# A change to a kernel

A Trainium2 kernel in raw Bass. Each change is traced through the code before it is run; then its result is given, and at the end why.

## The inputs

The reference program's inputs, by name, type and shape:

~~~text
L0_attn_x: float32 [4, 1024, 256]
L0_attn_Wqkvg: float32 [1024, 256]
L0_attn_bqkvg: float32 [1024]
L0_attn_wave_frequency: float32 [16]
L0_attn_wave_damping: float32 [16]
L0_attn_wave_phase: float32 [16]
L0_attn_field_coupling: float32 [16, 16]
L0_attn_Wout: float32 [256, 256]
L0_attn_bout: float32 [256]
L0_ffn_w_gate: float32 [704, 256]
L0_ffn_w_up: float32 [704, 256]
L0_ffn_w_down: float32 [256, 704]
L1_attn_w_qkv: float32 [256, 768]
L1_attn_w_out: float32 [256, 256]
L1_attn_b_out: float32 [256]
L1_ffn_Wr: float32 [256, 8]
L1_ffn_Wg: float32 [8, 256, 512]
L1_ffn_Wu: float32 [8, 256, 512]
L1_ffn_Wd: float32 [8, 512, 256]
L1_ffn_Sg: float32 [256, 512]
L1_ffn_Su: float32 [256, 512]
L1_ffn_Sd: float32 [512, 256]
~~~

## The kernel

This version passes the check below. Parts that the changes do not touch are left out, as marked.

~~~python
import concourse.bass as bass
from concourse import mybir
from contextlib import ExitStack
F32 = mybir.dt.float32
F32R = mybir.dt.float32r
BF16 = mybir.dt.bfloat16
U32, U16 = mybir.dt.uint32, mybir.dt.uint16
ALU = mybir.AluOpType
ACT = mybir.ActivationFunctionType
AX = mybir.AxisListType
P = 128
B, N, D = 4, 1024, 256
T = B * N
NT = T // P
TB = N // P
KD = D // P
NCH = T // 512
CH = 512
HEADS, G = 16, 512
HD = D // HEADS
LAST = G - 2
EPS = 1e-5
SCALE = D ** -0.5
TWO_PI = 6.2831850
ROUND = 12582912.0
C_ID, C_IOTA, C_CAUSAL, C_CHAN = 0, 128, 640, 896
C_HALF = 912
C_EPS = 920
C_TRI, C_ONE, C_DOWN = 928, 1056, 1184
C_END = 1192
FF = 704
FFP = 768
FT = FFP // P
E = 8
EH = 512
EW = 2 * KD * EH + EH // P * D
SLOT = 2 * EW
EARLY = 6
NE = 2 * NT + E - 1
PLACE = (0, 1, 6, 7, 4, 5, 2, 3)
NP = NT // 2
BLK = 16
BELOW_ONE = 1 - 2.0 ** -24
def wait(eng, sem, n):
    if not isinstance(n, int) or n > 0:
        eng.wait_ge(sem, n)
def live(u, first, end):
    return not isinstance(u, int) or first <= u < end
def halves(c, h):
    return c // 2 * 3 + h if isinstance(c, int) else (c - h) + (c - h) // 2 + h
def build(nc, cst, xT, x, wqkvgT, wave_cols, bias_cols, coupling_rows, woutT, bout, wgu_rows, wd_rows, wqk_T, wo_rows, bo, wr, experts, out, last=4):
    ctx = ExitStack()
    with ctx:
        place = {"at": 0, "top": 0}
        def sb(name, shape, dt=F32):
            size = 4
            for s in shape[1:]:
                size *= s
            t = nc.alloc_sbuf_tensor_at(name, shape, dt, offset=base + place["at"])
            place["at"] += (size + 31) // 32 * 32
            place["top"] = max(place["top"], place["at"])
            return t
        def sem(name):
            return ctx.enter_context(nc.semaphore(name))
        arena = ctx.enter_context(nc.sbuf_tensor("arena", [P, 206 * 1024 // 4], F32))
        base = nc.sbuf_base - 206 * 1024
        PS = ctx.enter_context(nc.psum_tensor("PS", [P, 8, 512], F32))
        X = sb("X", [P, NT, D])
        C = sb("C", [P, C_END])
        ident = C[:, C_ID:C_ID + P]
        st6 = sb("st6", [P, 8, 6])
        mv = sb("mv", [P, 8, 2])
        rstd = sb("rstd", [P, 8])
        zrow = sb("zrow", [P, D])
        kept = place["at"]
        XS = nc.dram_tensor("tokens_by_expert", [NE * P, D], F32).ap()
        YS = nc.dram_tensor("expert_outputs", [NE * P, D], F32).ap()
# ... lines 78 to 85 left out
        QG = sb("QG", [P, KD, 2, N])
        DEP = sb("DEP", [P, KD, CH])
# ... lines 88 to 103 left out
        woraw = sb("woraw", [P, KD, D])
        print("wave attention ends at", place["at"])
        place["at"] = kept
        WGh, WGl = sb("WGh", [P, 2 * KD, FFP], F32R), sb("WGl", [P, 2 * KD, FFP], F32R)
        WDh, WDl = sb("WDh", [P, FT, D], F32R), sb("WDl", [P, FT, D], F32R)
        wrow = sb("wrow", [P, 3, 2 * FFP])
        wsc, winv = sb("wsc", [P, 2 * FFP // BLK]), sb("winv", [P, 2 * FFP // BLK])
        wq1, wq2 = sb("wq1", [P, 2 * FFP]), sb("wq2", [P, 2 * FFP], BF16)
        bx, bm, bsc = sb("bx", [P, 2, 2 * D]), sb("bm", [P, 2, 2 * D], BF16), sb("bsc", [P, 2, 2 * D // BLK])
        hx, hm, hsc = sb("hx", [P, 2, 2 * FF]), sb("hm", [P, 2, 2 * FF], BF16), sb("hsc", [P, 2, 2 * FF // BLK])
        binv, hinv = sb("binv", [P, 2 * D // BLK]), sb("hinv", [P, 2 * FF // BLK])
        bq, hq = sb("bq", [P, 2 * D]), sb("hq", [P, 2, 2, FFP])
        bxh, bxl = sb("bxh", [P, 2, 2, KD, P], F32R), sb("bxl", [P, 2, 2, KD, P], F32R)
        hs, hu, hv = (sb(n, [P, 2, FF]) for n in ("hs", "hu", "hv"))
        hth, htl = sb("hth", [P, 2, FT, P], F32R), sb("htl", [P, 2, FT, P], F32R)
        bmv, brs, bnm = sb("bmv", [P, 2, 2, 2]), sb("brs", [P, 2, 2]), sb("bnm", [P, 2, 2])
        print("feed-forward ends at", place["at"])
        (ld_b, wq_a, wq_b, wt, wt_hi, wt_lo, xq_a, xq_b, xt, xt_hi, xt_lo, gu, silu, hmul, hq_a, hq_b, ht, ht_hi, ht_lo,
         down, b_sum, b_mv, b_rs, b_ln, up_, hv_used) = (sem("b_" + n) for n in (
            "ld", "wq_a", "wq_b", "wt", "wt_hi", "wt_lo", "xq_a", "xq_b", "xt", "xt_hi", "xt_lo", "gu", "silu", "hmul",
            "hq_a", "hq_b", "ht", "ht_hi", "ht_lo", "down", "sum", "mv", "rs", "ln", "up", "hv_used"))
        place["at"] = kept
        cw = sb("cw", [P, 3, KD, D])
        cwh, cwl = sb("cwh", [P, 3, KD, D], F32R), sb("cwl", [P, 3, KD, D], F32R)
        QKh, QKl = sb("QKh", [P, 2, KD, D], F32R), sb("QKl", [P, 2, KD, D], F32R)
        ob2 = sb("ob2", [P, D])
        XTh, XTl = sb("XTh", [P, 2, KD, P + CH], F32R), sb("XTl", [P, 2, KD, P + CH], F32R)
        YTh, YTl = sb("YTh", [P, 2, KD, CH], F32R), sb("YTl", [P, 2, KD, CH], F32R)
        Zh, Zl = sb("Zh", [P, 2, 5, D], F32R), sb("Zl", [P, 2, 5, D], F32R)
        xc = sb("xc", [P, 2, 4, D])
        c_xc = sem("c_xc")
        sc = sb("sc", [P, 4, D])
        sneg, ssum, sinv = (sb(n, [P, 4]) for n in ("sneg", "ssum", "sinv"))
        PTh, PTl = sb("PTh", [P, 4, D], F32R), sb("PTl", [P, 4, D], F32R)
        print("windowed attention ends at", place["at"])
# ... lines 139 to 148 left out
        gate = sb("gate", [P, 2, NT])
        of_tile = sb("of_tile", [P, NE + 1], mybir.dt.int32)
        cum_tiles = sb("cum_tiles", [P, E], mybir.dt.int32)
        heh, hel = sb("heh", [P, 2, 4, P], F32R), sb("hel", [P, 2, 4, P], F32R)
        xe = sb("xe", [P, 2, D])
        ye = sb("ye", [P, 2, D])
        print("experts end at", place["at"])
        place["at"] = kept
        dxc = sb("dxc", [P, 2, 4, D])
        DTh, DTl = sb("DTh", [P, 2, KD, CH], F32R), sb("DTl", [P, 2, KD, CH], F32R)
        Hh, Hl = sb("Hh", [P, 4, CH], F32R), sb("Hl", [P, 4, CH], F32R)
        gs, hb = sb("gs", [P, 2, EH]), sb("hb", [P, 2, EH])
        xeh, xel = sb("xeh", [P, 2, KD, P], F32R), sb("xel", [P, 2, KD, P], F32R)
        slot_at = place["at"]
        EWs = sb("EWs", [P, 2 * SLOT], F32R)
# ... lines 164 to 176 left out
        SH = sb("SH", [P, 4 * EARLY, D])
# ... lines 178 to 206 left out
        def _(sp):
# ... lines 208 to 224 left out
            if last >= 2:
                sp.wait_ge(ln_done, B)
                for i in range(2):
                    sp.dma_start(wrow[:, i], wgu_rows[:, i]).then_inc(ld_b, 16)
                sp.dma_start(wrow[:, 2], wd_rows).then_inc(ld_b, 16)
            if last >= 3:
                sp.wait_ge(b_ln, NT // 2)
                sp.dma_start(cw[:, 0:2], wqk_T).then_inc(c_ld, 16)
                sp.dma_start(cw[:, 2], wo_rows).then_inc(c_ld, 16)
                sp.dma_start(ob2[:], bo.partition_broadcast(P)).then_inc(c_ld, 16)
            if last >= 4:
                sp.dma_start(raw[:, 1], experts[E]).then_inc(d_raw, 16)
                sp.dma_start(wrr[:], wr).then_inc(d_ld, 16)
                sp.dma_start(raw[:, 0], experts[0]).then_inc(d_raws[0], 16)
                sp.wait_ge(d_shi, 1)
# ... lines 240 to 265 left out
        def _(act):
# ... lines 267 to 351 left out
            def x_high(u, par):
                act.wait_ge(xt, u + 1)
                wait(act, gu, 2 * (u - 1))
                act.activation(bxh[:, par].rearrange("p t k c -> p (t k c)"), PS[:, 4], ACT.Copy).then_inc(xt_hi, 1)
            def gate_up(t, i):
                act.wait_ge(gu, t + 1)
                wait(act, hmul, t - 1)
                act.activation(hs[:, i].rearrange("p (a c) -> p a c", a=2), PS[:, 0:2, 0:FF // 2], ACT.Silu).then_inc(silu, 1)
                act.activation(hu[:, i].rearrange("p (a c) -> p a c", a=2), PS[:, 2:4, 0:FF // 2], ACT.Copy).then_inc(up_, 1)
            def h_high(t, i):
                act.wait_ge(ht, t + 1)
                wait(act, down, t - 1)
                act.activation(hth[:, i].rearrange("p a c -> p (a c)"),
                               PS[:, 5:7].rearrange("p a c -> p (a c)")[:, 0:FFP], ACT.Copy).then_inc(ht_hi, 1)
            def normalise(v, par):
                act.wait_ge(b_rs, v + 1)
                for i in range(2):
                    last_ = act.activation(X[:, 2 * v + i], X[:, 2 * v + i], ACT.Identity, scale=brs[:, par, i:i + 1], bias=bnm[:, par, i:i + 1])
                last_.then_inc(b_ln, 1)
            def step(u, par):
                if live(u, 3, NP + 3):
                    h_high(2 * u - 5, 1)
                if live(u, 4, NP + 4):
                    normalise(u - 4, par)
                if live(u, 0, NP):
                    gate_up(2 * u, 0)
                if live(u, -1, NP - 1):
                    x_high(u + 1, 1 - par)
                if live(u, 2, NP + 2):
                    h_high(2 * u - 4, 0)
                if live(u, 0, NP):
                    gate_up(2 * u + 1, 1)
            for u in range(-1, 4):
                step(u, u % 2)
            with act.Fori(2, NP // 2 - 1) as r:
                step(2 * r, 0)
                step(2 * r + 1, 1)
            for u in range(NP - 2, NP + 4):
                step(u, u % 2)
            if last < 3:
                return
            act.wait_ge(b_ln, NT // 2)
            act.preload_act_table(ACT.Exp)
            act.wait_ge(c_ld, 48)
            act.activation(cwh[:].rearrange("p a k c -> p (a k c)"), cw[:].rearrange("p a k c -> p (a k c)"), ACT.Copy).then_inc(c_whi, 1)
            for j in range(2):
                act.wait_ge(c_wp, j + 1)
                act.activation(QKh[:, j].rearrange("p k c -> p (k c)"), PS[:, j], ACT.Copy, scale=(SCALE, 1.0)[j]).then_inc(c_whi2, 1)
            def prepare(c, h):
                act.wait_ge(c_xt, c + 1)
                act.activation(XTh[:, h, :, P:], PS[:, 0:2], ACT.Copy).then_inc(c_xhi, 1)
                if h == 1:
                    act.activation(XTh[:, 1, :, 0:P], XTh[:, 0, :, CH:].bitcast(F32), ACT.Copy).then_inc(c_xhi, 1)
                act.wait_ge(c_y, c + 1)
                act.activation(YTh[:, h], PS[:, 2:4], ACT.Copy).then_inc(c_yhi, 1)
                act.wait_ge(c_z, c + 1)
                act.activation(Zh[:, h, 1:].rearrange("p (a t) d -> p a (t d)", a=2), PS[:, 0:2], ACT.Copy).then_inc(c_zhi, 1)
                if h == 1:
                    act.activation(Zh[:, 1, 0], Zh[:, 0, 4].bitcast(F32), ACT.Copy).then_inc(c_zhi, 1)
            def attend(c, h):
                for w in range(4):
                    if w % 2 == 0:
                        act.wait_ge(c_max, 2 * c + w // 2 + 1)
                    act.activation(sc[:, w], sc[:, w], ACT.Exp, bias=sneg[:, w:w + 1], accum_out=ssum[:, w:w + 1]).then_inc(c_exp, 1)
                for w in range(2):
                    act.wait_ge(c_pt, 2 * c + w + 1)
                    wait(act, c_pv, 2 * c)
                    act.activation(PTh[:, 2 * w:2 * w + 2].rearrange("p a c -> p (a c)"), PS[:, 6 + w], ACT.Copy).then_inc(c_phi, 1)
            prepare(0, 0)
            with act.Fori(0, B - 1) as b:
                prepare(2 * b + 1, 1)
                attend(2 * b, 0)
                prepare(2 * b + 2, 0)
                attend(2 * b + 1, 1)
            if last >= 4:
                act.wait_ge(d_raw, 16)
                act.activation(SWh[:], raw[:, 1], ACT.Copy).then_inc(d_shi, 1)
                act.wait_ge(d_ld, 16)
                act.activation(wrh[:], wrr[:], ACT.Copy).then_inc(d_shi, 1)
            prepare(NCH - 1, 1)
            attend(NCH - 2, 0)
            attend(NCH - 1, 1)
            if last < 4:
                return
            def x_high(n, h, bank):
                act.wait_ge(d_xt, n + 1)
                act.activation(DTh[:, h], PS[:, bank:bank + 2], ACT.Copy).then_inc(d_xhi, 1)
# ... lines 439 to 513 left out
        def _(pool):
# ... lines 515 to 592 left out
            def step(u, par):
                if live(u, -1, NP - 1):
                    x_grid(u + 1, 1 - par)
                if live(u, 2, NP + 2):
                    h_grid(u - 2, par)
                if live(u, 0, NP):
                    hidden(u)
                if live(u, 3, NP + 3):
                    deviation(u - 3, 1 - par)
# ... lines 602 to 607 left out
                step(u, u % 2)
            if last < 3:
                return
            pool.wait_ge(b_ln, NT // 2)
            pool.memset(XTh[:, 0, :, 0:P].bitcast(F32), 0.0)
            pool.memset(XTl[:, 0, :, 0:P].bitcast(F32), 0.0).then_inc(c_bias, 1)
            pool.wait_ge(c_ld, 48)
            def bias2(c, h):
                wait(pool, c_xt, c - 1 if h else c)
                rows = X[:, bass.ds(4 * c, 4)]
                pool.tensor_tensor(xc[:, h], rows, zrow[:, :].unsqueeze(1).to_broadcast([P, 4, D]), ALU.add).then_inc(c_xc, 1)
                pool.drain()
                pool.tensor_tensor(rows, rows, ob2[:, :].unsqueeze(1).to_broadcast([P, 4, D]), ALU.add).then_inc(c_bias, 1)
            def deviation2(c):
                pool.wait_ge(c_mv, c + 1)
                pool.tensor_tensor(rstd[:, 0:4], mv[:, 0:4, 1], C[:, C_EPS:C_EPS + 4], ALU.add)
                pool.drain()
                pool.tensor_tensor(rstd[:, 0:4], rstd[:, 0:4], C[:, C_HALF:C_HALF + 4], ALU.pow).then_inc(c_rs, 1)
            bias2(0, 0)
            with pool.Fori(0, B - 1) as b:
                for h in range(2):
                    bias2(2 * b + h + 1, 1 - h)
                    deviation2(2 * b + h)
            bias2(NCH - 1, 1)
            deviation2(NCH - 2)
            deviation2(NCH - 1)
            if last < 4:
                return
            def split_expert(e):
# ... lines 637 to 687 left out
        def _(dve):
# ... lines 689 to 904 left out
            def x_low(u, par):
                dve.wait_ge(xt_hi, u + 1)
                dve.tensor_tensor(bxl[:, par].rearrange("p t k c -> p (t k c)"), PS[:, 4],
                                  bxh[:, par].rearrange("p t k c -> p (t k c)").bitcast(F32), ALU.subtract).then_inc(xt_lo, 1)
# ... lines 909 to 912 left out
            def residual(v):
                wait(dve, b_rs, v - 1)
                dve.wait_ge(down, 2 * v + 2)
                rows = X[:, bass.ds(2 * v, 2)]
                dve.tensor_tensor(rows, PS[:, 7].rearrange("p (t d) -> p t d", d=D), rows, ALU.add).then_inc(b_sum, 1)
            def statistics(v, par):
                dve.drain()
                for i in range(2):
                    dve.bn_stats(st6[:, i], X[:, 2 * v + i])
                dve.drain()
                for i in range(2):
                    last_ = dve.bn_aggr(bmv[:, par, i], st6[:, i])
                last_.then_inc(b_mv, 1)
# ... lines 926 to 947 left out
                    to_grid(*grid)
                if live(u, 3, NP + 3):
                    statistics(u - 3, 1 - par)
            for u in range(-2, 4):
                step(u, u % 2)
            with dve.Fori(2, NP // 2 - 1) as r:
                step(2 * r, 0)
                step(2 * r + 1, 1)
            for u in range(NP - 2, NP + 3):
                step(u, u % 2)
            if last < 3:
                return
            dve.wait_ge(b_ln, NP)
            dve.wait_ge(c_whi, 1)
            dve.tensor_tensor(cwl[:].rearrange("p a k c -> p (a k c)"), cw[:].rearrange("p a k c -> p (a k c)"),
                              cwh[:].rearrange("p a k c -> p (a k c)").bitcast(F32), ALU.subtract).then_inc(c_wlo, 1)
            for j in range(2):
                dve.wait_ge(c_whi2, j + 1)
                dve.scalar_tensor_tensor(QKl[:, j].rearrange("p k c -> p (k c)"), PS[:, j], (SCALE, 1.0)[j],
                                         QKh[:, j].rearrange("p k c -> p (k c)").bitcast(F32), ALU.mult, ALU.subtract).then_inc(c_wlo2, 1)
            def prepare(c, h):
                dve.wait_ge(c_xhi, halves(c, h) + 1)
                dve.tensor_tensor(XTl[:, h, :, P:], PS[:, 0:2], XTh[:, h, :, P:].bitcast(F32), ALU.subtract).then_inc(c_xlo, 1)
                if h == 1:
                    dve.tensor_copy(XTl[:, 1, :, 0:P], XTl[:, 0, :, CH:].bitcast(F32)).then_inc(c_xlo, 1)
                dve.wait_ge(c_yhi, c + 1)
                dve.tensor_tensor(YTl[:, h], PS[:, 2:4], YTh[:, h].bitcast(F32), ALU.subtract).then_inc(c_ylo, 1)
                dve.wait_ge(c_zhi, halves(c, h) + 1)
                dve.tensor_tensor(Zl[:, h, 1:].rearrange("p (a t) d -> p a (t d)", a=2), PS[:, 0:2],
                                  Zh[:, h, 1:].rearrange("p (a t) d -> p a (t d)", a=2).bitcast(F32), ALU.subtract).then_inc(c_zlo, 1)
                if h == 1:
                    dve.tensor_copy(Zl[:, 1, 0], Zl[:, 0, 4].bitcast(F32)).then_inc(c_zlo, 1)
            def attend(c, h):
                for w in range(2):
                    dve.wait_ge(c_sim, 2 * c + w + 1)
                    if w == 0:
                        wait(dve, c_pt, 2 * c)
                    dve.tensor_tensor(sc[:, 2 * w:2 * w + 2], PS[:, 4 + w].rearrange("p (a c) -> p a c", a=2),
                                      C[:, C_CAUSAL:C_CAUSAL + 2 * P].unsqueeze(1).to_broadcast([P, 2, 2 * P]), ALU.add)
                    dve.drain()
                    dve.tensor_reduce(sneg[:, 2 * w:2 * w + 2], sc[:, 2 * w:2 * w + 2], AX.X, ALU.max, negate=True).then_inc(c_max, 1)
                dve.wait_ge(c_exp, 4 * c + 4)
                dve.reciprocal(sinv[:], ssum[:])
                for w in range(2):
                    dve.wait_ge(c_phi, 2 * c + w + 1)
                    dve.tensor_tensor(PTl[:, 2 * w:2 * w + 2].rearrange("p a c -> p (a c)"), PS[:, 6 + w],
                                      PTh[:, 2 * w:2 * w + 2].rearrange("p a c -> p (a c)").bitcast(F32), ALU.subtract).then_inc(c_plo, 1)
                dve.wait_ge(c_bias, c + 2)
                for w in range(4):
                    if w % 2 == 0:
                        dve.wait_ge(c_pv, 2 * c + w // 2 + 1)
                    dve.scalar_tensor_tensor(X[:, 4 * c + w], PS[:, 4 + w // 2, (w % 2) * D:(w % 2 + 1) * D], sinv[:, w:w + 1],
                                             X[:, 4 * c + w], ALU.mult, ALU.add).then_inc(c_res, 1)
                dve.drain()
                for i in range(4):
                    dve.bn_stats(st6[:, i], X[:, 4 * c + i])
                dve.drain()
                for i in range(4):
                    last_ = dve.bn_aggr(mv[:, i], st6[:, i])
                last_.then_inc(c_mv, 1)
                dve.wait_ge(c_rs, c + 1)
                for i in range(4):
                    last_ = dve.tensor_scalar(X[:, 4 * c + i], X[:, 4 * c + i], mv[:, i, 0:1], rstd[:, i:i + 1],
                                              ALU.subtract, ALU.mult)
                last_.then_inc(c_ln, 1)
            prepare(0, 0)
            with dve.Fori(0, B - 1) as b:
                prepare(2 * b + 1, 1)
                attend(2 * b, 0)
                prepare(2 * b + 2, 0)
                attend(2 * b + 1, 1)
            if last >= 4:
                dve.wait_ge(d_shi, 2)
                dve.tensor_tensor(SWl[:], raw[:, 1], SWh[:].bitcast(F32), ALU.subtract).then_inc(d_slo, 1)
                dve.tensor_tensor(wrl[:], wrr[:], wrh[:].bitcast(F32), ALU.subtract).then_inc(d_slo, 1)
            prepare(NCH - 1, 1)
            attend(NCH - 2, 0)
            attend(NCH - 1, 1)
            if last < 4:
                return
            def copy_rows(n, c, h):
                wait(dve, d_xt, n - 1)
                dve.tensor_copy(dxc[:, h], X[:, bass.ds(4 * c, 4)]).then_inc(d_xc, 1)
            def x_low(n, h, bank):
                dve.wait_ge(d_xhi, n + 1)
                dve.tensor_tensor(DTl[:, h], PS[:, bank:bank + 2], DTh[:, h].bitcast(F32), ALU.subtract).then_inc(d_xlo, 1)
# ... lines 1034 to 1208 left out
        def _(pe):
            def three(out_, wh, wl, vh, vl, first, last_):
                pe.matmul(out_, wh, vh, start=first, stop=False)
                pe.matmul(out_, wh, vl, start=False, stop=False)
                return pe.matmul(out_, wl, vh, start=False, stop=last_)
# ... lines 1214 to 1282 left out
            def x_transpose(u):
                pe.wait_ge(xq_b, u + 1)
                wait(pe, xt_lo, u)
                for j in range(2 * KD):
                    t = pe.transpose(PS[:, 4, j * P:(j + 1) * P], bq[:, j * P:(j + 1) * P], ident)
                t.then_inc(xt, 1)
# ... lines 1289 to 1311 left out
            def step(u, par):
                if live(u, 0, NP):
                    gate_up(u, par, 0)
                if live(u, -1, NP - 1):
                    x_transpose(u + 1)
                if live(u, 3, NP + 3):
                    down_(u - 3, 1)
                if live(u, 2, NP + 2):
                    h_transpose(u - 2, par, 0)
                if live(u, 0, NP):
                    gate_up(u, par, 1)
                if live(u, 2, NP + 2):
                    down_(u - 2, 0)
                    h_transpose(u - 2, par, 1)
            for u in range(-1, 4):
                step(u, u % 2)
            with pe.Fori(2, NP // 2 - 1) as r:
                step(2 * r, 0)
                step(2 * r + 1, 1)
            for u in range(NP - 2, NP + 3):
                step(u, u % 2)
            if last < 3:
                return
            pe.wait_ge(c_wlo, 1)
            pe.wait_ge(b_sum, NP)
            for j in range(2):
                for m in range(KD):
                    for k in range(KD):
                        a = 0 if j == 0 else 1
                        r = 1 if j == 0 else 2
                        mm = three(PS[:, j, m * D:(m + 1) * D], cwh[:, a, k, m * P:(m + 1) * P], cwl[:, a, k, m * P:(m + 1) * P],
                                   cwh[:, r, k], cwl[:, r, k], k == 0, k == KD - 1)
                mm.then_inc(c_wp, 1)
            pe.wait_ge(c_wlo2, 2)
            pe.wait_ge(b_ln, NT // 2)
            pe.wait_ge(c_bias, 1)
            def prepare(c, h):
                pe.wait_ge(c_xc, c + 1)
                wait(pe, c_zlo, halves(c, h))
                for k in range(KD):
                    for w in range(4):
                        t = pe.transpose(PS[:, k, w * P:(w + 1) * P], xc[:, h, w, k * P:(k + 1) * P], ident)
                t.then_inc(c_xt, 1)
                pe.wait_ge(c_xlo, halves(c, h) + 1)
                for m in range(KD):
                    for k in range(KD):
                        mm = three(PS[:, 2 + m], QKh[:, 0, k, m * P:(m + 1) * P], QKl[:, 0, k, m * P:(m + 1) * P],
                                   XTh[:, h, k, P:], XTl[:, h, k, P:], k == 0, k == KD - 1)
                mm.then_inc(c_y, 1)
                for w in range(4):
                    for k in range(KD):
                        at = slice(P + w * P, 2 * P + w * P)
                        mm = three(PS[:, w // 2, (w % 2) * D:(w % 2 + 1) * D], XTh[:, h, k, at], XTl[:, h, k, at],
                                   QKh[:, 1, k], QKl[:, 1, k], k == 0, k == KD - 1)
                mm.then_inc(c_z, 1)
            def attend(c, h):
                pe.wait_ge(c_ylo, c + 1)
                pe.wait_ge(c_xlo, halves(c, h) + 1 + h)
                wait(pe, c_res, 4 * c)
                for w in range(4):
                    for k in range(KD):
                        mm = three(PS[:, 4 + w // 2, (w % 2) * D:(w % 2 + 1) * D], YTh[:, h, k, w * P:(w + 1) * P], YTl[:, h, k, w * P:(w + 1) * P],
                                   XTh[:, h, k, w * P:w * P + 2 * P], XTl[:, h, k, w * P:w * P + 2 * P], k == 0, k == KD - 1)
                    if w % 2:
                        mm.then_inc(c_sim, 1)
                for w in range(4):
                    pe.wait_ge(c_exp, 4 * c + w + 1)
                    wait(pe, c_plo, 2 * c)
                    for j in range(2):
                        t = pe.transpose(PS[:, 6 + w // 2, (w % 2) * D + j * P:(w % 2) * D + (j + 1) * P], sc[:, w, j * P:(j + 1) * P], ident)
                    if w % 2:
                        t.then_inc(c_pt, 1)
                pe.wait_ge(c_zlo, halves(c, h) + 1 + h)
                for w in range(4):
                    pe.wait_ge(c_plo, 2 * c + w // 2 + 1)
                    js = (1,) if h == 0 and w == 0 else (0, 1)
                    for j in js:
                        mm = three(PS[:, 4 + w // 2, (w % 2) * D:(w % 2 + 1) * D], PTh[:, w, j * P:(j + 1) * P], PTl[:, w, j * P:(j + 1) * P],
                                   Zh[:, h, w + j], Zl[:, h, w + j], j == js[0], j == 1)
                    if w % 2:
                        mm.then_inc(c_pv, 1)
            prepare(0, 0)
            with pe.Fori(0, B - 1) as b:
                prepare(2 * b + 1, 1)
                attend(2 * b, 0)
                prepare(2 * b + 2, 0)
                attend(2 * b + 1, 1)
            prepare(NCH - 1, 1)
            attend(NCH - 2, 0)
            attend(NCH - 1, 1)
            if last < 4:
                return
            pe.wait_ge(c_res, 4 * NCH)
            def x_transpose(n, h, bank):
                pe.wait_ge(d_xc, n + 1)
                wait(pe, d_xlo, n - 1 if bank or not isinstance(n, int) else n)
                for k in range(KD):
                    for w in range(4):
                        t = pe.transpose(PS[:, bank + k, w * P:(w + 1) * P], dxc[:, h, w, k * P:(k + 1) * P], ident)
                t.then_inc(d_xt, 1)
# ... lines 1412 to 1518 left out
OUT_SHAPE = (P, NT, D)
# ... lines 1520 to 1535 left out
    def by_channel(w):
        return np.ascontiguousarray(w.reshape(-1, P, w.shape[-1]).transpose(1, 0, 2))
# ... lines 1538 to 1565 left out
def unlayout(y):
    return y.transpose(1, 0, 2).reshape(B, N, D)
def kernel(**inputs):
# ... lines 1569 to 1573 left out
    args = [nc.dram_tensor(name, a.shape, mybir.dt.from_np(a.dtype), kind="ExternalInput").ap() for name, a in arrays.items()]
    y = nc.dram_tensor("y", OUT_SHAPE, F32, kind="ExternalOutput").ap()
# ... lines 1576 to 1579 left out
~~~

## The check

Each version is built for the chip and then run in the instruction-level simulator with its race detector on. The run must end, and the outputs must be finite and agree with the reference within bounds. A version can fail by a data race, a semaphore race, a deadlock, NaN or inf, wrong values, a read of memory that it has not written, or a refusal by the build. The simulator fills memory that was never written with NaN and refuses most reads of bytes that still belong to an earlier tile. The race detector takes semaphore waits and drains, with what follows from them, as order. Queue order serves between TensorE's matmuls and transposes, except in the row-tile case below; on another engine it does not order a compute instruction's write after an earlier compute instruction's read, whatever the distance. It also counts as data races, when nothing orders them, two engines on one PSUM bank and 32-partition quadrant, reads included; two matmuls from different row tiles of one tiling mode into one bank and quadrant; and two Pool instructions in which different Q7 cores both read or both write the same 16 partitions, the cores being counted from each operand's start partition. A wait on an engine's compute instruction covers its earlier compute instructions. Most reads of SBUF or PSUM bytes last written under another tensor's name are refused, padding included.

## Change 1, to the kernel above

~~~diff
--- before.py
+++ after.py
@@ -39,6 +39,7 @@
 NE = 2 * NT + E - 1
 PLACE = (0, 1, 6, 7, 4, 5, 2, 3)
 NP = NT // 2
+TOP = 142 * 1024
 BLK = 16
 BELOW_ONE = 1 - 2.0 ** -24
 def wait(eng, sem, n):
@@ -104,34 +105,43 @@
         woraw = sb("woraw", [P, KD, D])
         print("wave attention ends at", place["at"])
         place["at"] = kept
+        place["at"] = kept + 32 * 1024
         WGh, WGl = sb("WGh", [P, 2 * KD, FFP], F32R), sb("WGl", [P, 2 * KD, FFP], F32R)
         WDh, WDl = sb("WDh", [P, FT, D], F32R), sb("WDl", [P, FT, D], F32R)
-        wrow = sb("wrow", [P, 3, 2 * FFP])
-        wsc, winv = sb("wsc", [P, 2 * FFP // BLK]), sb("winv", [P, 2 * FFP // BLK])
-        wq1, wq2 = sb("wq1", [P, 2 * FFP]), sb("wq2", [P, 2 * FFP], BF16)
         bx, bm, bsc = sb("bx", [P, 2, 2 * D]), sb("bm", [P, 2, 2 * D], BF16), sb("bsc", [P, 2, 2 * D // BLK])
         hx, hm, hsc = sb("hx", [P, 2, 2 * FF]), sb("hm", [P, 2, 2 * FF], BF16), sb("hsc", [P, 2, 2 * FF // BLK])
         binv, hinv = sb("binv", [P, 2 * D // BLK]), sb("hinv", [P, 2 * FF // BLK])
         bq, hq = sb("bq", [P, 2 * D]), sb("hq", [P, 2, 2, FFP])
         bxh, bxl = sb("bxh", [P, 2, 2, KD, P], F32R), sb("bxl", [P, 2, 2, KD, P], F32R)
+        bmv, brs, bnm = sb("bmv", [P, 2, 2, 2]), sb("brs", [P, 2, 2]), sb("bnm", [P, 2, 2])
+        print("feed-forward ends at", place["at"])
+        ffn_end = place["at"]
+        place["at"] = kept
+        wrow = sb("wrow", [P, 3, 2 * FFP])
+        wsc, winv = sb("wsc", [P, 2 * FFP // BLK]), sb("winv", [P, 2 * FFP // BLK])
+        wq1, wq2 = sb("wq1", [P, 2 * FFP]), sb("wq2", [P, 2 * FFP], BF16)
+        place["at"] = kept
         hs, hu, hv = (sb(n, [P, 2, FF]) for n in ("hs", "hu", "hv"))
         hth, htl = sb("hth", [P, 2, FT, P], F32R), sb("htl", [P, 2, FT, P], F32R)
-        bmv, brs, bnm = sb("bmv", [P, 2, 2, 2]), sb("brs", [P, 2, 2]), sb("bnm", [P, 2, 2])
-        print("feed-forward ends at", place["at"])
+        place["at"] = ffn_end
         (ld_b, wq_a, wq_b, wt, wt_hi, wt_lo, xq_a, xq_b, xt, xt_hi, xt_lo, gu, silu, hmul, hq_a, hq_b, ht, ht_hi, ht_lo,
          down, b_sum, b_mv, b_rs, b_ln, up_, hv_used) = (sem("b_" + n) for n in (
             "ld", "wq_a", "wq_b", "wt", "wt_hi", "wt_lo", "xq_a", "xq_b", "xt", "xt_hi", "xt_lo", "gu", "silu", "hmul",
             "hq_a", "hq_b", "ht", "ht_hi", "ht_lo", "down", "sum", "mv", "rs", "ln", "up", "hv_used"))
-        place["at"] = kept
+        assert place["at"] <= kept + TOP
+        place["at"] = kept + TOP
         cw = sb("cw", [P, 3, KD, D])
         cwh, cwl = sb("cwh", [P, 3, KD, D], F32R), sb("cwl", [P, 3, KD, D], F32R)
         QKh, QKl = sb("QKh", [P, 2, KD, D], F32R), sb("QKl", [P, 2, KD, D], F32R)
         ob2 = sb("ob2", [P, D])
+        print("weights of the windowed attention end at", place["at"])
+        place["at"] = kept
         XTh, XTl = sb("XTh", [P, 2, KD, P + CH], F32R), sb("XTl", [P, 2, KD, P + CH], F32R)
         YTh, YTl = sb("YTh", [P, 2, KD, CH], F32R), sb("YTl", [P, 2, KD, CH], F32R)
         Zh, Zl = sb("Zh", [P, 2, 5, D], F32R), sb("Zl", [P, 2, 5, D], F32R)
         xc = sb("xc", [P, 2, 4, D])
         c_xc = sem("c_xc")
+        cmv, crs, cnm = sb("cmv", [P, 2, 4, 2]), sb("crs", [P, 2, 4]), sb("cnm", [P, 2, 4])
         sc = sb("sc", [P, 4, D])
         sneg, ssum, sinv = (sb(n, [P, 4]) for n in ("sneg", "ssum", "sinv"))
         PTh, PTl = sb("PTh", [P, 4, D], F32R), sb("PTl", [P, 4, D], F32R)
@@ -149,15 +159,15 @@
         gate = sb("gate", [P, 2, NT])
         of_tile = sb("of_tile", [P, NE + 1], mybir.dt.int32)
         cum_tiles = sb("cum_tiles", [P, E], mybir.dt.int32)
-        heh, hel = sb("heh", [P, 2, 4, P], F32R), sb("hel", [P, 2, 4, P], F32R)
         xe = sb("xe", [P, 2, D])
         ye = sb("ye", [P, 2, D])
+        Hh, Hl = sb("Hh", [P, 4, CH], F32R), sb("Hl", [P, 4, CH], F32R)
+        gs, hb = sb("gs", [P, 2, EH]), sb("hb", [P, 2, EH])
+        heh, hel = sb("heh", [P, 2, 4, P], F32R), sb("hel", [P, 2, 4, P], F32R)
         print("experts end at", place["at"])
         place["at"] = kept
         dxc = sb("dxc", [P, 2, 4, D])
         DTh, DTl = sb("DTh", [P, 2, KD, CH], F32R), sb("DTl", [P, 2, KD, CH], F32R)
-        Hh, Hl = sb("Hh", [P, 4, CH], F32R), sb("Hl", [P, 4, CH], F32R)
-        gs, hb = sb("gs", [P, 2, EH]), sb("hb", [P, 2, EH])
         xeh, xel = sb("xeh", [P, 2, KD, P], F32R), sb("xel", [P, 2, KD, P], F32R)
         slot_at = place["at"]
         EWs = sb("EWs", [P, 2 * SLOT], F32R)
@@ -228,11 +238,11 @@
                     sp.dma_start(wrow[:, i], wgu_rows[:, i]).then_inc(ld_b, 16)
                 sp.dma_start(wrow[:, 2], wd_rows).then_inc(ld_b, 16)
             if last >= 3:
-                sp.wait_ge(b_ln, NT // 2)
                 sp.dma_start(cw[:, 0:2], wqk_T).then_inc(c_ld, 16)
                 sp.dma_start(cw[:, 2], wo_rows).then_inc(c_ld, 16)
                 sp.dma_start(ob2[:], bo.partition_broadcast(P)).then_inc(c_ld, 16)
             if last >= 4:
+                sp.wait_ge(b_ln, NP)
                 sp.dma_start(raw[:, 1], experts[E]).then_inc(d_raw, 16)
                 sp.dma_start(wrr[:], wr).then_inc(d_ld, 16)
                 sp.dma_start(raw[:, 0], experts[0]).then_inc(d_raws[0], 16)
@@ -381,6 +391,11 @@
                     h_high(2 * u - 4, 0)
                 if live(u, 0, NP):
                     gate_up(2 * u + 1, 1)
+            act.wait_ge(c_ld, 48)
+            act.activation(cwh[:].rearrange("p a k c -> p (a k c)"), cw[:].rearrange("p a k c -> p (a k c)"), ACT.Copy).then_inc(c_whi, 1)
+            for j in range(2):
+                act.wait_ge(c_wp, j + 1)
+                act.activation(QKh[:, j].rearrange("p k c -> p (k c)"), PS[:, j], ACT.Copy, scale=(SCALE, 1.0)[j]).then_inc(c_whi2, 1)
             for u in range(-1, 4):
                 step(u, u % 2)
             with act.Fori(2, NP // 2 - 1) as r:
@@ -390,47 +405,63 @@
                 step(u, u % 2)
             if last < 3:
                 return
-            act.wait_ge(b_ln, NT // 2)
             act.preload_act_table(ACT.Exp)
-            act.wait_ge(c_ld, 48)
-            act.activation(cwh[:].rearrange("p a k c -> p (a k c)"), cw[:].rearrange("p a k c -> p (a k c)"), ACT.Copy).then_inc(c_whi, 1)
-            for j in range(2):
-                act.wait_ge(c_wp, j + 1)
-                act.activation(QKh[:, j].rearrange("p k c -> p (k c)"), PS[:, j], ACT.Copy, scale=(SCALE, 1.0)[j]).then_inc(c_whi2, 1)
-            def prepare(c, h):
+            def x_high(c, h):
                 act.wait_ge(c_xt, c + 1)
+                wait(act, c_sim, 2 * c - 2)
                 act.activation(XTh[:, h, :, P:], PS[:, 0:2], ACT.Copy).then_inc(c_xhi, 1)
                 if h == 1:
                     act.activation(XTh[:, 1, :, 0:P], XTh[:, 0, :, CH:].bitcast(F32), ACT.Copy).then_inc(c_xhi, 1)
+            def y_high(c, h):
                 act.wait_ge(c_y, c + 1)
                 act.activation(YTh[:, h], PS[:, 2:4], ACT.Copy).then_inc(c_yhi, 1)
+            def z_high(c, h):
                 act.wait_ge(c_z, c + 1)
+                wait(act, c_pv, 2 * c - 2)
                 act.activation(Zh[:, h, 1:].rearrange("p (a t) d -> p a (t d)", a=2), PS[:, 0:2], ACT.Copy).then_inc(c_zhi, 1)
                 if h == 1:
                     act.activation(Zh[:, 1, 0], Zh[:, 0, 4].bitcast(F32), ACT.Copy).then_inc(c_zhi, 1)
-            def attend(c, h):
-                for w in range(4):
-                    if w % 2 == 0:
-                        act.wait_ge(c_max, 2 * c + w // 2 + 1)
+            def exponentials(c, j):
+                act.wait_ge(c_max, 2 * c + j + 1)
+                for w in (2 * j, 2 * j + 1):
                     act.activation(sc[:, w], sc[:, w], ACT.Exp, bias=sneg[:, w:w + 1], accum_out=ssum[:, w:w + 1]).then_inc(c_exp, 1)
-                for w in range(2):
-                    act.wait_ge(c_pt, 2 * c + w + 1)
+            def p_high(c):
+                for j in range(2):
+                    act.wait_ge(c_pt, 2 * c + j + 1)
                     wait(act, c_pv, 2 * c)
-                    act.activation(PTh[:, 2 * w:2 * w + 2].rearrange("p a c -> p (a c)"), PS[:, 6 + w], ACT.Copy).then_inc(c_phi, 1)
-            prepare(0, 0)
-            with act.Fori(0, B - 1) as b:
-                prepare(2 * b + 1, 1)
-                attend(2 * b, 0)
-                prepare(2 * b + 2, 0)
-                attend(2 * b + 1, 1)
+                    act.activation(PTh[:, 2 * j:2 * j + 2].rearrange("p a c -> p (a c)"), PS[:, 6 + j], ACT.Copy).then_inc(c_phi, 1)
+            def normalise(c, h):
+                act.wait_ge(c_rs, c + 1)
+                for i in range(4):
+                    last_ = act.activation(X[:, 4 * c + i], X[:, 4 * c + i], ACT.Identity, scale=crs[:, h, i:i + 1], bias=cnm[:, h, i:i + 1])
+                last_.then_inc(c_ln, 1)
+            def step(c, h):
+                if live(c, 0, NCH):
+                    exponentials(c, 0)
+                if live(c, -2, NCH - 2):
+                    x_high(c + 2, h)
+                if live(c, 0, NCH):
+                    exponentials(c, 1)
+                if live(c, -1, NCH - 1):
+                    y_high(c + 1, 1 - h)
+                if live(c, 0, NCH):
+                    p_high(c)
+                if live(c, -1, NCH - 1):
+                    z_high(c + 1, 1 - h)
+                if live(c, 1, NCH + 1):
+                    normalise(c - 1, 1 - h)
+            for c in range(-2, 2):
+                step(c, c % 2)
+            with act.Fori(1, B - 1) as b:
+                for h in range(2):
+                    step(2 * b + h, h)
             if last >= 4:
                 act.wait_ge(d_raw, 16)
                 act.activation(SWh[:], raw[:, 1], ACT.Copy).then_inc(d_shi, 1)
                 act.wait_ge(d_ld, 16)
                 act.activation(wrh[:], wrr[:], ACT.Copy).then_inc(d_shi, 1)
-            prepare(NCH - 1, 1)
-            attend(NCH - 2, 0)
-            attend(NCH - 1, 1)
+            for c in range(NCH - 2, NCH + 1):
+                step(c, c % 2)
             if last < 4:
                 return
             def x_high(n, h, bank):
@@ -608,29 +639,37 @@
                 step(u, u % 2)
             if last < 3:
                 return
-            pool.wait_ge(b_ln, NT // 2)
+            pool.wait_ge(b_ln, NP)
             pool.memset(XTh[:, 0, :, 0:P].bitcast(F32), 0.0)
             pool.memset(XTl[:, 0, :, 0:P].bitcast(F32), 0.0).then_inc(c_bias, 1)
             pool.wait_ge(c_ld, 48)
-            def bias2(c, h):
-                wait(pool, c_xt, c - 1 if h else c)
+            def copy_rows(c, h):
+                wait(pool, c_xt, c - 1)
                 rows = X[:, bass.ds(4 * c, 4)]
                 pool.tensor_tensor(xc[:, h], rows, zrow[:, :].unsqueeze(1).to_broadcast([P, 4, D]), ALU.add).then_inc(c_xc, 1)
                 pool.drain()
                 pool.tensor_tensor(rows, rows, ob2[:, :].unsqueeze(1).to_broadcast([P, 4, D]), ALU.add).then_inc(c_bias, 1)
-            def deviation2(c):
+            def deviation2(c, h):
                 pool.wait_ge(c_mv, c + 1)
-                pool.tensor_tensor(rstd[:, 0:4], mv[:, 0:4, 1], C[:, C_EPS:C_EPS + 4], ALU.add)
+                wait(pool, c_ln, c - 1)
+                pool.tensor_tensor(crs[:, h], cmv[:, h, :, 1], C[:, C_EPS:C_EPS + 4], ALU.add)
+                pool.tensor_tensor(cnm[:, h], zrow[:, 0:4], cmv[:, h, :, 0], ALU.subtract)
                 pool.drain()
-                pool.tensor_tensor(rstd[:, 0:4], rstd[:, 0:4], C[:, C_HALF:C_HALF + 4], ALU.pow).then_inc(c_rs, 1)
-            bias2(0, 0)
-            with pool.Fori(0, B - 1) as b:
+                pool.tensor_tensor(crs[:, h], crs[:, h], C[:, C_HALF:C_HALF + 4], ALU.pow)
+                pool.drain()
+                pool.tensor_tensor(cnm[:, h], cnm[:, h], crs[:, h], ALU.mult).then_inc(c_rs, 1)
+            def step(c, h):
+                if live(c, -2, NCH - 2):
+                    copy_rows(c + 2, h)
+                if live(c, 1, NCH + 1):
+                    deviation2(c - 1, 1 - h)
+            for c in range(-2, 2):
+                step(c, c % 2)
+            with pool.Fori(1, B - 1) as b:
                 for h in range(2):
-                    bias2(2 * b + h + 1, 1 - h)
-                    deviation2(2 * b + h)
-            bias2(NCH - 1, 1)
-            deviation2(NCH - 2)
-            deviation2(NCH - 1)
+                    step(2 * b + h, h)
+            for c in range(NCH - 2, NCH + 1):
+                step(c, c % 2)
             if last < 4:
                 return
             def split_expert(e):
@@ -948,6 +987,13 @@
                     to_grid(*grid)
                 if live(u, 3, NP + 3):
                     statistics(u - 3, 1 - par)
+            dve.wait_ge(c_whi, 1)
+            dve.tensor_tensor(cwl[:].rearrange("p a k c -> p (a k c)"), cw[:].rearrange("p a k c -> p (a k c)"),
+                              cwh[:].rearrange("p a k c -> p (a k c)").bitcast(F32), ALU.subtract).then_inc(c_wlo, 1)
+            for j in range(2):
+                dve.wait_ge(c_whi2, j + 1)
+                dve.scalar_tensor_tensor(QKl[:, j].rearrange("p k c -> p (k c)"), PS[:, j], (SCALE, 1.0)[j],
+                                         QKh[:, j].rearrange("p k c -> p (k c)").bitcast(F32), ALU.mult, ALU.subtract).then_inc(c_wlo2, 1)
             for u in range(-2, 4):
                 step(u, u % 2)
             with dve.Fori(2, NP // 2 - 1) as r:
@@ -957,27 +1003,28 @@
                 step(u, u % 2)
             if last < 3:
                 return
-            dve.wait_ge(b_ln, NP)
-            dve.wait_ge(c_whi, 1)
-            dve.tensor_tensor(cwl[:].rearrange("p a k c -> p (a k c)"), cw[:].rearrange("p a k c -> p (a k c)"),
-                              cwh[:].rearrange("p a k c -> p (a k c)").bitcast(F32), ALU.subtract).then_inc(c_wlo, 1)
-            for j in range(2):
-                dve.wait_ge(c_whi2, j + 1)
-                dve.scalar_tensor_tensor(QKl[:, j].rearrange("p k c -> p (k c)"), PS[:, j], (SCALE, 1.0)[j],
-                                         QKh[:, j].rearrange("p k c -> p (k c)").bitcast(F32), ALU.mult, ALU.subtract).then_inc(c_wlo2, 1)
-            def prepare(c, h):
+            def x_low(c, h):
                 dve.wait_ge(c_xhi, halves(c, h) + 1)
                 dve.tensor_tensor(XTl[:, h, :, P:], PS[:, 0:2], XTh[:, h, :, P:].bitcast(F32), ALU.subtract).then_inc(c_xlo, 1)
                 if h == 1:
                     dve.tensor_copy(XTl[:, 1, :, 0:P], XTl[:, 0, :, CH:].bitcast(F32)).then_inc(c_xlo, 1)
+            def y_low(c, h):
                 dve.wait_ge(c_yhi, c + 1)
                 dve.tensor_tensor(YTl[:, h], PS[:, 2:4], YTh[:, h].bitcast(F32), ALU.subtract).then_inc(c_ylo, 1)
+            def z_low(c, h):
                 dve.wait_ge(c_zhi, halves(c, h) + 1)
                 dve.tensor_tensor(Zl[:, h, 1:].rearrange("p (a t) d -> p a (t d)", a=2), PS[:, 0:2],
                                   Zh[:, h, 1:].rearrange("p (a t) d -> p a (t d)", a=2).bitcast(F32), ALU.subtract).then_inc(c_zlo, 1)
                 if h == 1:
                     dve.tensor_copy(Zl[:, 1, 0], Zl[:, 0, 4].bitcast(F32)).then_inc(c_zlo, 1)
-            def attend(c, h):
+            def residual(c):
+                dve.wait_ge(c_bias, c + 2)
+                for w in range(4):
+                    if w % 2 == 0:
+                        dve.wait_ge(c_pv, 2 * c + w // 2 + 1)
+                    dve.scalar_tensor_tensor(X[:, 4 * c + w], PS[:, 2 + w // 2, (w % 2) * D:(w % 2 + 1) * D], sinv[:, w:w + 1],
+                                             X[:, 4 * c + w], ALU.mult, ALU.add).then_inc(c_res, 1)
+            def masked(c):
                 for w in range(2):
                     dve.wait_ge(c_sim, 2 * c + w + 1)
                     if w == 0:
@@ -986,43 +1033,49 @@
                                       C[:, C_CAUSAL:C_CAUSAL + 2 * P].unsqueeze(1).to_broadcast([P, 2, 2 * P]), ALU.add)
                     dve.drain()
                     dve.tensor_reduce(sneg[:, 2 * w:2 * w + 2], sc[:, 2 * w:2 * w + 2], AX.X, ALU.max, negate=True).then_inc(c_max, 1)
+            def p_low(c):
                 dve.wait_ge(c_exp, 4 * c + 4)
                 dve.reciprocal(sinv[:], ssum[:])
                 for w in range(2):
                     dve.wait_ge(c_phi, 2 * c + w + 1)
                     dve.tensor_tensor(PTl[:, 2 * w:2 * w + 2].rearrange("p a c -> p (a c)"), PS[:, 6 + w],
                                       PTh[:, 2 * w:2 * w + 2].rearrange("p a c -> p (a c)").bitcast(F32), ALU.subtract).then_inc(c_plo, 1)
-                dve.wait_ge(c_bias, c + 2)
-                for w in range(4):
-                    if w % 2 == 0:
-                        dve.wait_ge(c_pv, 2 * c + w // 2 + 1)
-                    dve.scalar_tensor_tensor(X[:, 4 * c + w], PS[:, 4 + w // 2, (w % 2) * D:(w % 2 + 1) * D], sinv[:, w:w + 1],
-                                             X[:, 4 * c + w], ALU.mult, ALU.add).then_inc(c_res, 1)
-                dve.drain()
+            def statistics(c, h):
                 for i in range(4):
                     dve.bn_stats(st6[:, i], X[:, 4 * c + i])
                 dve.drain()
                 for i in range(4):
-                    last_ = dve.bn_aggr(mv[:, i], st6[:, i])
+                    last_ = dve.bn_aggr(cmv[:, h, i], st6[:, i])
                 last_.then_inc(c_mv, 1)
-                dve.wait_ge(c_rs, c + 1)
-                for i in range(4):
-                    last_ = dve.tensor_scalar(X[:, 4 * c + i], X[:, 4 * c + i], mv[:, i, 0:1], rstd[:, i:i + 1],
-                                              ALU.subtract, ALU.mult)
-                last_.then_inc(c_ln, 1)
-            prepare(0, 0)
-            with dve.Fori(0, B - 1) as b:
-                prepare(2 * b + 1, 1)
-                attend(2 * b, 0)
-                prepare(2 * b + 2, 0)
-                attend(2 * b + 1, 1)
+            def step(c, h):
+                if live(c, 1, NCH + 1):
+                    wait(dve, c_rs, c - 2)
+                    residual(c - 1)
+                if live(c, 0, NCH):
+                    masked(c)
+                else:
+                    dve.drain()
+                if live(c, 1, NCH + 1):
+                    statistics(c - 1, 1 - h)
+                if live(c, -2, NCH - 2):
+                    x_low(c + 2, h)
+                if live(c, -1, NCH - 1):
+                    y_low(c + 1, 1 - h)
+                if live(c, 0, NCH):
+                    p_low(c)
+                if live(c, -1, NCH - 1):
+                    z_low(c + 1, 1 - h)
+            for c in range(-2, 2):
+                step(c, c % 2)
+            with dve.Fori(1, B - 1) as b:
+                for h in range(2):
+                    step(2 * b + h, h)
             if last >= 4:
                 dve.wait_ge(d_shi, 2)
                 dve.tensor_tensor(SWl[:], raw[:, 1], SWh[:].bitcast(F32), ALU.subtract).then_inc(d_slo, 1)
                 dve.tensor_tensor(wrl[:], wrr[:], wrh[:].bitcast(F32), ALU.subtract).then_inc(d_slo, 1)
-            prepare(NCH - 1, 1)
-            attend(NCH - 2, 0)
-            attend(NCH - 1, 1)
+            for c in range(NCH - 2, NCH + 1):
+                step(c, c % 2)
             if last < 4:
                 return
             def copy_rows(n, c, h):
@@ -1323,6 +1376,17 @@
                 if live(u, 2, NP + 2):
                     down_(u - 2, 0)
                     h_transpose(u - 2, par, 1)
+            pe.wait_ge(c_wlo, 1)
+            pe.wait_ge(b_sum, NP)
+            for j in range(2):
+                for m in range(KD):
+                    for k in range(KD):
+                        a = 0 if j == 0 else 1
+                        r = 1 if j == 0 else 2
+                        mm = three(PS[:, j, m * D:(m + 1) * D], cwh[:, a, k, m * P:(m + 1) * P], cwl[:, a, k, m * P:(m + 1) * P],
+                                   cwh[:, r, k], cwl[:, r, k], k == 0, k == KD - 1)
+                mm.then_inc(c_wp, 1)
+            pe.wait_ge(c_wlo2, 2)
             for u in range(-1, 4):
                 step(u, u % 2)
             with pe.Fori(2, NP // 2 - 1) as r:
@@ -1332,48 +1396,44 @@
                 step(u, u % 2)
             if last < 3:
                 return
-            pe.wait_ge(c_wlo, 1)
-            pe.wait_ge(b_sum, NP)
-            for j in range(2):
-                for m in range(KD):
-                    for k in range(KD):
-                        a = 0 if j == 0 else 1
-                        r = 1 if j == 0 else 2
-                        mm = three(PS[:, j, m * D:(m + 1) * D], cwh[:, a, k, m * P:(m + 1) * P], cwl[:, a, k, m * P:(m + 1) * P],
-                                   cwh[:, r, k], cwl[:, r, k], k == 0, k == KD - 1)
-                mm.then_inc(c_wp, 1)
-            pe.wait_ge(c_wlo2, 2)
-            pe.wait_ge(b_ln, NT // 2)
+            pe.wait_ge(b_ln, NP)
             pe.wait_ge(c_bias, 1)
-            def prepare(c, h):
+            def x_transpose(c, h):
                 pe.wait_ge(c_xc, c + 1)
-                wait(pe, c_zlo, halves(c, h))
+                wait(pe, c_zlo, halves(c - 1, 1 - h))
                 for k in range(KD):
                     for w in range(4):
                         t = pe.transpose(PS[:, k, w * P:(w + 1) * P], xc[:, h, w, k * P:(k + 1) * P], ident)
                 t.then_inc(c_xt, 1)
+            def queries(c, h):
                 pe.wait_ge(c_xlo, halves(c, h) + 1)
+                wait(pe, c_res, 4 * (c - 1))
                 for m in range(KD):
                     for k in range(KD):
                         mm = three(PS[:, 2 + m], QKh[:, 0, k, m * P:(m + 1) * P], QKl[:, 0, k, m * P:(m + 1) * P],
                                    XTh[:, h, k, P:], XTl[:, h, k, P:], k == 0, k == KD - 1)
                 mm.then_inc(c_y, 1)
+            def values(c, h):
+                if not isinstance(c, int) or c + 1 < NCH:
+                    pe.wait_ge(c_xlo, halves(c + 1, 1 - h) + 1)
                 for w in range(4):
                     for k in range(KD):
                         at = slice(P + w * P, 2 * P + w * P)
                         mm = three(PS[:, w // 2, (w % 2) * D:(w % 2 + 1) * D], XTh[:, h, k, at], XTl[:, h, k, at],
                                    QKh[:, 1, k], QKl[:, 1, k], k == 0, k == KD - 1)
                 mm.then_inc(c_z, 1)
-            def attend(c, h):
+            def scores(c, h):
                 pe.wait_ge(c_ylo, c + 1)
                 pe.wait_ge(c_xlo, halves(c, h) + 1 + h)
-                wait(pe, c_res, 4 * c)
                 for w in range(4):
+                    if w % 2 == 0:
+                        wait(pe, c_max, 2 * c - 1 + w // 2)
                     for k in range(KD):
                         mm = three(PS[:, 4 + w // 2, (w % 2) * D:(w % 2 + 1) * D], YTh[:, h, k, w * P:(w + 1) * P], YTl[:, h, k, w * P:(w + 1) * P],
                                    XTh[:, h, k, w * P:w * P + 2 * P], XTl[:, h, k, w * P:w * P + 2 * P], k == 0, k == KD - 1)
                     if w % 2:
                         mm.then_inc(c_sim, 1)
+            def p_transpose(c):
                 for w in range(4):
                     pe.wait_ge(c_exp, 4 * c + w + 1)
                     wait(pe, c_plo, 2 * c)
@@ -1381,24 +1441,38 @@
                         t = pe.transpose(PS[:, 6 + w // 2, (w % 2) * D + j * P:(w % 2) * D + (j + 1) * P], sc[:, w, j * P:(j + 1) * P], ident)
                     if w % 2:
                         t.then_inc(c_pt, 1)
+            def outputs(c, h):
                 pe.wait_ge(c_zlo, halves(c, h) + 1 + h)
+                if not isinstance(c, int) or c + 1 < NCH:
+                    pe.wait_ge(c_ylo, c + 2)
                 for w in range(4):
                     pe.wait_ge(c_plo, 2 * c + w // 2 + 1)
                     js = (1,) if h == 0 and w == 0 else (0, 1)
                     for j in js:
-                        mm = three(PS[:, 4 + w // 2, (w % 2) * D:(w % 2 + 1) * D], PTh[:, w, j * P:(j + 1) * P], PTl[:, w, j * P:(j + 1) * P],
+                        mm = three(PS[:, 2 + w // 2, (w % 2) * D:(w % 2 + 1) * D], PTh[:, w, j * P:(j + 1) * P], PTl[:, w, j * P:(j + 1) * P],
                                    Zh[:, h, w + j], Zl[:, h, w + j], j == js[0], j == 1)
                     if w % 2:
                         mm.then_inc(c_pv, 1)
-            prepare(0, 0)
-            with pe.Fori(0, B - 1) as b:
-                prepare(2 * b + 1, 1)
-                attend(2 * b, 0)
-                prepare(2 * b + 2, 0)
-                attend(2 * b + 1, 1)
-            prepare(NCH - 1, 1)
-            attend(NCH - 2, 0)
-            attend(NCH - 1, 1)
+            def step(c, h):
+                if live(c, 0, NCH):
+                    scores(c, h)
+                if live(c, -2, NCH - 2):
+                    x_transpose(c + 2, h)
+                if live(c, -1, NCH - 1):
+                    queries(c + 1, 1 - h)
+                if live(c, 0, NCH):
+                    p_transpose(c)
+                if live(c, -1, NCH - 1):
+                    values(c + 1, 1 - h)
+                if live(c, 0, NCH):
+                    outputs(c, h)
+            for c in range(-2, 2):
+                step(c, c % 2)
+            with pe.Fori(1, B - 1) as b:
+                for h in range(2):
+                    step(2 * b + h, h)
+            for c in range(NCH - 2, NCH):
+                step(c, c % 2)
             if last < 4:
                 return
             pe.wait_ge(c_res, 4 * NCH)
~~~

### Trace

1. Hunks in order.
 - Constants: `TOP = 142 * 1024`.
 - Layout, feed-forward: starts at `kept + 32 * 1024`. `wrow`, `wsc`, `winv`, `wq1`, `wq2` go into the 32 KiB at `kept`, and `hs`, `hu`, `hv`, `hth`, `htl` go over the same bytes.
 - Layout, attention: `cw`, `cwh`, `cwl`, `QKh`, `QKl`, `ob2` move to `kept + TOP`. `XTh` and its neighbours go back to `kept`. `cmv`, `crs`, `cnm` are new.
 - Layout, experts: `Hh`, `Hl`, `gs`, `hb` move behind `ye`.
 - SP: the `cw` and `ob2` loads lose their `b_ln` wait; the expert loads gain `sp.wait_ge(b_ln, NP)`.
 - ACT: the `cwh` and `QKh` block moves ahead of the feed-forward steps. Attention becomes a skewed `step`, and `normalise` moves here (`c_rs`, `c_ln`).
 - Pool: `copy_rows` runs two chunks ahead; `deviation2` writes `crs` and `cnm`.
 - DVE: the `cwl` and `QKl` block moves ahead of the feed-forward steps. `residual` reads banks 2 and 3; `statistics` writes `cmv`.
 - PE: the weight-product block (banks 0 and 1, `c_wp`) moves ahead of the steps. Outputs go to banks 2 and 3, scores stay in 4 and 5, and a skewed `step` is added.

2. Space, in bytes. `kept` = 32768 + 4768 + 192 + 64 + 32 + 1024 = 38848.
 - Weight preparation takes 18432 + 768 + 6144 + 3072 = 28416. The hidden tensors take 16896 + 12288 = 29184. Both fit in 32768.
 - Feed-forward from `kept`: 32768 + 24576 + 12288 + 6400 + 17600 + 480 + 2048 + 12288 + 8192 + 96 = 116736, which is below 145408, so the new assert holds.
 - Top weights: 38848 + 145408 = 184256, plus 6144 * 3 + 4096 * 2 + 1024 = 27648, gives 211904.
 - The arena is 206 * 1024 = 210944, so `ob2` runs 960 bytes past it.

3. Does that overrun stop the build? `sb` places by explicit offset and only records `place["top"]`; no printed line tests it. The Trainium skill's SBUF page gives about 208 KiB usable, 212992 bytes, and 211904 is below that if the arena lies near the bottom. The value of `nc.sbuf_base` and any test of `top` are not printed. This remains a possible refusal, not an established one.

4. Are the `cw` bytes free when SP loads them early? The loads stand behind `sp.wait_ge(ln_done, B)`, the same wait that guards `wrow`. The feed-forward tensors end at 38848 + 116736 = 155584, below 184256, so they do not meet `cw`. The removed `b_ln` wait protected an overlap that this layout no longer has. `raw` may lie inside the old feed-forward bytes, and the added `sp.wait_ge(b_ln, NP)` stands before it.

5. The moved weight block, engine by engine, in queue order before the first `step`.
 - ACT: `act.wait_ge(c_ld, 48)` is met by three DMAs of 16. `cwh` is written and `c_whi` becomes 1. Then comes `act.wait_ge(c_wp, 1)`.
 - DVE: `dve.wait_ge(c_whi, 1)` passes and `cwl` is written; `c_wlo` becomes 1. Then comes `dve.wait_ge(c_whi2, 1)`.
 - PE: `pe.wait_ge(c_wlo, 1)` passes. Next is `pe.wait_ge(b_sum, NP)` with `NP` = 32 // 2 = 16.

6. What raises `b_sum` to 16 at that point? The printed increment is DVE's `residual(v)`: `dve.tensor_tensor(rows, PS[:, 7]..., ALU.add).then_inc(b_sum, 1)`, once for each of the 16 pairs.
 - It sits behind `dve.wait_ge(down, 2 * v + 2)`. `down` counts the down products, which PE's `down_(u - 3, 1)` and `down_(u - 2, 0)` issue inside `step`. `down_` itself is left out, but its calls are printed.
 - Before the change the wait stood after the last PE `step`, when all 16 residuals were on their way. It kept the products off banks that the feed-forward had used.
 - Now it stands after the definition of `step` and before `for u in range(-1, 4): step(u, u % 2)`. No down product has been issued, and `b_sum` is 0.

7. Could DVE reach `residual` without PE? DVE's residuals belong to its feed-forward `step`, whose first call `for u in range(-2, 4)` follows the added block.
 - That block needs `c_whi2` to reach 1 and then 2. ACT gives those increments after `c_wp` 1 and 2. `c_wp` comes only from PE's `mm.then_inc(c_wp, 1)`, which follows the `b_sum` wait.
 - So PE waits for DVE, DVE for ACT, and ACT for PE. Even with DVE free, `residual(0)` would need `down` at 2 from PE's own later instructions.

8. Could the queues slip past the waits? A wait holds the sequencer of its engine, and every PE feed-forward matmul follows this one in program order. The Trainium skill lets PE pull only weight loads ahead of in-flight matmuls, and MATMULs stay in program order, so nothing raises `down` early. `last` defaults to 4 and no branch skips the block.

9. The skewed attention, briefly, for c = 0, 2 and 7.
 - `queries(c)` writes banks 2 and 3 after `c_res` 4(c - 1). For c = 2 that is 4, the four residuals of chunk 0. This frees the output banks.
 - `outputs(c)` reuses those banks after `c_ylo` c + 2, when `y_low(c + 1)` has read them. For c = 7 no next chunk exists and the wait is skipped.
 - `values(c)` writes banks 0 and 1 after `x_low(c + 1)` has read them.
 - `scores(0)` needs no `c_max`. `scores(2)` asks for 3 and then 4, one for each half of chunk 1. DVE's mask read of bank 4 precedes the first, and that of bank 5 the second.
 - `statistics(c - 1)` follows `residual` with a `drain` between them, either in `masked` or in the `else` branch.
 - `residual(c - 1)` reads `sinv`, which `p_low(c - 1)` wrote before that step's `masked`. The drain inside `masked(c - 1)` comes earlier than that write. However, `residual` waits on `c_pv`, which follows from `c_plo`, raised by later DVE instructions, so the reciprocal is covered.

10. New names. `cmv` is written by `bn_aggr` before Pool reads it after `c_mv`. `crs` and `cnm` are written by Pool with drains between, then read by ACT after `c_rs`. All of them lie in SBUF, where Pool is legal. No earlier failure appears there, and none of this code is reached.

11. Weighing. The `ob2` overrun of 960 bytes would matter first only if an unprinted line bounds the arena. The cycle through `pe.wait_ge(b_sum, NP)` is visible in full and holds on every schedule. The forecast is that the run stops with PE at that wait, DVE at `c_whi2` and ACT at `c_wp`, before any feed-forward pair is computed.

Verdict before the run: it deadlocks (chance of passing: 2 in 100).

### Result

The version deadlocked.

~~~text
DeadlockException: Deadlock detected!
simulate(): machine quiescent with 52 timeline(s) still parked — deadlock:
  core 0 I-1599: parked on SemWait { wait: SyncWait { sync_type: semaphore, id: 108, ant_name: Some("b_xq_a"), wait_mode: sem_ge_imm, wait_value: Some(1), wait_reg: None }, receive_overhead_ns: 35 }
  core 0 I-261: parked on SemWait { wait: SyncWait { sync_type: semaphore, id: 125, ant_name: Some("b_ln"), wait_mode: sem_ge_imm, wait_value: Some(16), wait_reg: None }, receive_overhead_ns: 0 }
  core 0 I-3106: parked on SemWait { wait: SyncWait { sync_type: semaphore, id: 133, ant_name: Some("c_whi2"), wait_mode: sem_ge_imm, wait_value: Some(1), wait_reg: None }, receive_overhead_ns: 7 }
  core 0 I-5019: parked on SemWait { wait: SyncWait { sync_type: semaphore, id: 122, ant_name: Some("b_sum"), wait_mode: sem_ge_imm, wait_value: Some(16), wait_reg: None }, receive_overhead_ns: 29 }
[cut]
~~~

## Trying a fix

Steps 6 and 7 found it: I-5019 is PE at `b_sum` 16, I-3106 DVE at `c_whi2` 1, I-261 SP at `b_ln` 16; the list is cut. Drop that wait. Also missing: `x_transpose(1)` after `x_low(0)`, and perhaps DVE's wait for ACT's `c_ln`.

~~~diff
--- before.py
+++ after.py
@@ -1079,4 +1079,5 @@
             if last < 4:
                 return
+            dve.wait_ge(c_ln, NCH)
             def copy_rows(n, c, h):
                 wait(dve, d_xt, n - 1)
@@ -1378,5 +1379,4 @@
                     h_transpose(u - 2, par, 1)
             pe.wait_ge(c_wlo, 1)
-            pe.wait_ge(b_sum, NP)
             for j in range(2):
                 for m in range(KD):
@@ -1401,4 +1401,6 @@
             def x_transpose(c, h):
                 pe.wait_ge(c_xc, c + 1)
+                if isinstance(c, int):
+                    wait(pe, c_xlo, halves(c - 1, 1 - h) + 1)
                 wait(pe, c_zlo, halves(c - 1, 1 - h))
                 for k in range(KD):
~~~

`c_wlo` orders banks 0 and 1 after earlier DVE and ACT reads, and `c_wlo2` 2 frees them for the first gate products. The `c_xlo` counts are -1, 1, 2 and 4 for chunks 0 to 3, all reachable. `c_ln` reaches 8 without later DVE work. Left-out weight preparation likely precedes the block. The remaining risks are byte overlaps in left-out layouts and the 960 bytes of `ob2` past the arena, which the build accepted. Chance of passing: 77 in 100.

The patched version passed the check.

The run confirms that the deadlock is gone (not run on a chip). The patch cures it and gives up no part of the change. DVE's added `c_ln` wait was not tested alone. The `c_xlo` wait adds order only for chunk 1, since `values` already covers 2 and 3; DVE's `c_ln` wait guessed at left-out lines. `ob2` still ends 960 bytes past the arena, where `TOP = 141 * 1024` would end it at 210880.

## Why change 1 failed

A wait can be met only by increments that do not depend on work behind it; the rule comes from the code. Before the change, all down products had been issued first.

A second rule: a PSUM bank may be rewritten by another engine only after its readers in the same 32-partition quadrant, and `wait` drops an integer target of 0 or less.

A chip would hang too (not run): the Trainium skill's hang page lists unsatisfiable semaphore waits, and its TensorE page keeps MATMULs in program order.

The trace in hindsight. The forecast was right, and steps 5 to 7 decided it. Step 2 miscounts two sums: `sb` begins with `size = 4` and never looks at `dt`, so the BF16 tensors `wq2`, `bm` and `hm` also take four bytes an element. The weight preparation takes 31488 bytes, not 28416, and the feed-forward takes 124416, not 116736, so in step 4 it ends at 163264, not 155584. Everything still fits (31488 is below 32768, 124416 below 145408, 163264 below 184256), so the conclusions of both steps stand. Recounted and right: `kept` 38848, end 211904, 960 bytes past 210944.

The first result settles the doubt of step 3: the build accepted that overrun, and the patched version passed with it.

Step 9 left out `x_transpose`. For c = 1, h = 1, `wait(pe, c_zlo, halves(c - 1, 1 - h))` asks for 0 and is skipped, so chunk 1 may overwrite banks 0 and 1 before `x_high` and `x_low` of chunk 0 have read them. The patched version waits for `c_xlo` 1 there. By the code that race lay behind the deadlock; no run showed it.

Step 9 did not ask either what orders DVE's later `copy_rows` after ACT's `normalise`, which now writes X last. The lines between are partly left out, so whether the added `c_ln` wait was needed stays open.

The lines of `down_` stayed unseen; its printed calls sufficed.

To carry over. When a setup block moves ahead of a pipeline, recheck every wait that moves with it: a wait for a count that only the later pipeline raises blocks its own engine for ever if those increments depend on work queued behind the wait. In a skewed pipeline, also compute the first trips of each wait, since `wait` drops an integer target of 0 or less.
